# A change to a kernel

A Trainium2 kernel in raw Bass. Each change is traced through the code before it is run; then its result is given, and at the end why.

## The inputs

From the reference program:

~~~python
kernel_name = 'mk_seq_preln_d1_jaxref_r4_64e654'
~~~

The reference program's inputs, by name, type and shape:

~~~text
L0_attn_X: float32 [8, 2048, 256]
L0_attn_W_Q: float32 [256, 256]
L0_attn_W_K: float32 [256, 256]
L0_attn_W_V: float32 [256, 256]
L0_ffn_w_gate: float32 [704, 256]
L0_ffn_w_up: float32 [704, 256]
L0_ffn_w_down: float32 [256, 704]
~~~

## The kernel

This version passes the check below. Parts that the changes do not touch are left out, as marked.

~~~python
from contextlib import ExitStack
import numpy as np
import concourse.bass as bass
from concourse import mybir
F32 = mybir.dt.float32
F32R = mybir.dt.float32r
I32 = mybir.dt.int32
ALU = mybir.AluOpType
ACT = mybir.ActivationFunctionType
AX = mybir.AxisListType
P = 128
B, L, D = 8, 2048, 256
F = 704
KT = D // P
T = L // P
CH = 512
NC = L // CH
CT = CH // P
GAMMA, SCALE_BASE, EPS = 0.9, 512.0, 1e-5
ZERO_FROM = int(np.ceil(np.log(2.0 ** -126) / np.log(GAMMA)))
BAND = max(d for d in range(T) if d * P - (P - 1) < ZERO_FROM)
ND = 2 * BAND + 1
QB = 16
XB, HB = D // QB, F // QB
PIECES = [(0, 256), (256, 256), (512, F - 512)]
HK = -(-F // P)
HCOL = [min(k * P, F - P) for k in range(HK)]
WC = F * D // P
WB = WC // QB
MAGIC = 1.5 * 2.0 ** 22
EXPONENT = 0x7F800000
SIXTH = 1.0 / 6.0
BELOW = 1.0 - 2.0 ** -22
PASSES = ((0, 0), (0, 1), (1, 0))
PRIME = 3
RING = 3
XR = 4
W_SLOTS = 3
def band(t):
    return list(range(max(0, t - BAND), min(T, t + BAND + 1)))
def groups(t):
    bs = band(t)
    size = CT if 0 < t < T - 1 else CT - 1
    first = len(bs) % size or size
    return [bs[:first]] + [bs[i:i + size] for i in range(first, len(bs), size)]
# ... lines 46 to 49 left out
    def step(s, has, weights=False):
# ... lines 51 to 81 left out
def build(nc, X, WQ, WK, WV, WG, WU, WD, rot_tab, decay_tab, eye, out):
    first_plan, loop_plan, end_plan = plan_slots()
    NS0, NS = len(first_plan), len(loop_plan)
    assert NS % RING == 0
    NCH = B * NC
    with ExitStack() as ctx:
        def sb(name, shape, dt=F32):
            return ctx.enter_context(nc.sbuf_tensor(name, shape, dt))
        def sem(name):
# ... lines 91 to 124 stand in the diff
        aggr_pad = sb("aggr_pad", [P, 1])
        minus_half = sb("minus_half", [P, CT])
        smax, nmax = sb("smax", [P, 2]), sb("nmax", [P, 2])
        psum_row = sb("psum_row", [P, 2, 2])
# ... lines 129 to 139 stand in the diff
        pv_out, dn_out = acc[:, 0, :], acc[:, 1, :]
        t_bank = [ring[0], ring[1]]
        v_bank = [ring[2][:, :].rearrange("p (t d) -> p t d", t=2), acc[:, :, :]]
        ident_in, decay_in, wqkv_in = sem("ident_in"), sem("decay_in"), sem("wqkv_in")
        w_loaded = [sem(f"w_{n}_loaded") for n in ("gate", "up", "down")]
# ... lines 145 to 157 stand in the diff
        stored = [sem(f"stored{i}") for i in range(XR)]
        filled, hi_done, freed = sem("filled"), sem("hi_done"), sem("freed")
        scored, maxed, nmax_set, exped, summed, decayed = sem("scored"), sem("maxed"), sem("nmax_set"), sem("exped"), sem("summed"), sem("decayed")
        pv_done, dn_done, x1_done, y_done = sem("pv_done"), sem("dn_done"), sem("x1_done"), sem("y_done")
        ln2_step, ln2_var, ln2_rstd = sem("ln2_step"), sem("ln2_var"), sem("ln2_rstd")
        xq_step, xg_ready, xq_ready = sem("xq_step"), sem("xg_ready"), sem("xq_ready")
        x_levelled, h_levelled = sem("x_levelled"), sem("h_levelled")
        hq_step, hv_ready, hg_ready, hq_ready = sem("hq_step"), sem("hv_ready"), sem("hg_ready"), sem("hq_ready")
# ... lines 166 to 168 left out
        first, last = (0, 0, first_plan), (B - 1, NS0 + (B - 1) * NS, end_plan)
        def has(at, t):
            return t < T and (t >= 0 or at[2] is not first_plan)
        def tile(at, t):
            return at[0] * T + t
        def nth(at, *key):
            return at[1] + at[2][key]
        def bank(at, *key):
            before = 0 if at[2] is first_plan else NS0 if at[2] is loop_plan else NS0 + (B - 1) * NS
            return ring[(before + at[2][key]) % RING]
# ... lines 179 to 181 left out
        def blocks(ap):
            return ap.rearrange("p (b k) -> p b k", k=QB)
        def spread(ap, n):
            return ap.unsqueeze(2).to_broadcast([ap.shape[0], n, QB])
        def w_jobs(i):
            m, j = divmod(i, W_SLOTS)
            src = w_stage[m]
# ... lines 189 to 195 left out
            def to(piece):
                p0, w = PIECES[piece]
                return 2 * p0 + (w if up else 0)
            if j < KT:
                moves = [(r * P, src[:, r * D + j * P:r * D + (j + 1) * P]) for r in range(4)]
                return moves, [(0, P, n * 2 * P, 2 * P, lambda x, n=n: w_gu[x][:, j, to(n):to(n) + 2 * P]) for n in range(2)]
            moves = [(k * P, src[:, 4 * D + k * P:4 * D + (k + 1) * P]) for k in range(KT)] + [(KT * P, src[:, 5 * D:5 * D + P])]
            return moves, [(0, P, 0, 2 * P, lambda x: w_gu[x][:, :, to(2):to(2) + P]), (0, P, 2 * P, P, lambda x: w_gu[x][:, :, to(2) + P:to(2) + P + P // 2])]
        def w_view(ap, dst):
            return ap.rearrange("p (a n) -> p a n", a=dst.shape[1]) if len(dst.shape) == 3 else ap
# ... lines 206 to 212 stand in the diff
                rows = X[bass.ds(b * L + c * CH, CH), :].rearrange("(t p) d -> p t d", p=P)
# ... lines 214 to 223 stand in the diff
                if not keep:
                    sp.wait_ge(v_split, 2 * g + 2 + PRIME)
                    for x in range(2):
                        sp.dma_start(v_dram[to, c, x].rearrange("o p t d -> p (o t) d"), vals[x][:, tiles, :].bitcast(F32)).then_inc(v_out[c], 16)
# ... lines 228 to 265 stand in the diff
                sp.dma_start(x_res[:, t % XR, :], X[bass.ds(j * L + t * P, P), :]).then_inc(res_loaded[t % XR], 16)
            def store(j, t):
                sp.wait_ge(y_done, j * T + t + 1)
                sp.dma_start(out[bass.ds(j * L + t * P, P), :], x_res[:, t % XR, :]).then_inc(stored[t % XR], 16)
            def load_keys(j, c):
                sp.wait_ge(scored, 2 * (j * T + T - 1) + c // 2 + 1)
                for x in range(2):
                    sp.dma_start(keys[x][:, :, c * CH:(c + 1) * CH].bitcast(F32), k_dram[bass.ds(j + 1, 1), c, x].rearrange("o p k n -> p (o k) n")).then_inc(k_back[c], 16)
            def load_values(j, c):
                sp.wait_ge(pv_done, j * T + min(c * CT + CT - 1 + BAND, T - 1) + 1)
                for x in range(2):
                    sp.dma_start(vals[x][:, c * CT:(c + 1) * CT, :].bitcast(F32), v_dram[bass.ds(j + 1, 1), c, x].rearrange("o p t d -> p (o t) d")).then_inc(v_back[c], 16)
            def step(j, s, is_first, more):
# ... lines 279 to 288 stand in the diff
                        load_values(j, c)
                    if user >= T - 1 and s == 0 and not is_first:
                        load_values(j - 1, c)
# ... lines 292 to 305 stand in the diff
                for s in range(T):
                    step(j, s, False, True)
            for s in range(T):
                step(B - 1, s, False, False)
            for t in range(T - XR, T):
                store(B - 1, t)
            for i in range(XR):
                sp.wait_ge(stored[i], B * T // XR * 16)
        @block.tensor
        def _(pe):
# ... lines 316 to 323 left out
            def chunk_x(i, c):
                pe.wait_ge(xn_ready, i * NC + c + 1)
                for k in range(KT):
                    for t in range(CT):
                        mm = pe.transpose(t_bank[k][:, t * P:(t + 1) * P], x_in[c % 2][:, t, k * P:(k + 1) * P], ident[:])
                    mm.then_inc(xt_filled, 1)
            def chunk(i, c, following):
                g, x = i * NC + c, xT[c % 2]
                pe.wait_ge(xt_split, KT * g + KT)
                for o in range(4):
                    if o % 2 == 0:
                        pe.wait_ge(rotated, 2 * (g - 1) + o // 2 + 1 + PRIME)
# ... lines 336 to 341 left out
                for h in range(2):
                    pe.wait_ge(v_split, 2 * (g - 1) + h + 1 + PRIME)
# ... lines 344 to 354 left out
            for c in range(NC):
                chunk(B - 1, c, (B - 1, c + 1) if c + 1 < NC else None)
            def slot(at, *key):
                pe.wait_ge(freed, nth(at, *key) - (RING - 1) + PRIME)
                return bank(at, *key)
            def copied(at, *key):
# ... lines 361 to 367 stand in the diff
                    if o % 2 == 0 and (s or at[2] is not first_plan):
                        pe.wait_ge(exped, 2 * g - 1 + o // 2)
                    mm = product(score[:, o, :], lambda a, k: q_st[s % 2][:, a, k, :],
                                 lambda m, k: keys[m][:, k, o * CH:(o + 1) * CH], range(KT))
                    if o % 2:
                        mm.then_inc(scored, 1)
                    if o == 1:
                        attend_begun(at, s - 1)
            def weights(at, i):
                dst = slot(at, "w", i)
                pe.wait_ge(w_quant, i // W_SLOTS + 1)
# ... lines 379 to 398 left out
            def attend(at, t, meanwhile, later):
# ... lines 400 to 406 left out
                for g, bs in enumerate(gs):
# ... lines 408 to 412 left out
                    for kb in bs:
                        if at[2] is not first_plan and kb % CT == 0 and t == max(0, kb - BAND):
                            pe.wait_ge(v_back[kb // CT], batch * 32)
# ... lines 416 to 428 left out
            def h_transposed(at, t):
                if has(at, t):
                    pe.wait_ge(hq_ready, tile(at, t) + 1)
# ... lines 432 to 436 left out
            def gate_up(at, t):
                if has(at, t):
                    copied(at, "xqT", t)
                    for p, (p0, w) in enumerate(PIECES):
                        dst = slot(at, "gu", t, p)
                        product(dst[:, 0:2 * w], lambda a, k: xqT[a][:, k, :],
                                lambda m, k: w_gu[m][:, k, 2 * p0:2 * (p0 + w)], range(KT)).then_inc(filled, 1)
# ... lines 444 to 449 stand in the diff
                        pe.wait_ge(x1_done, tile(at, t + 3) + 1)
                    product(dn_out, lambda a, k: hT[a][:, k, :], lambda m, k: w_dn[m][:, k, :],
                            range(HK)).then_inc(dn_done, 1)
# ... lines 453 to 462 left out
            pe.wait_ge(rotated, 2 * NCH + PRIME)
            pe.wait_ge(v_split, 2 * NCH + PRIME)
            for s in range(T):
                step(first, s)
            with pe.Fori(1, B) as j:
                at = later(j)
                for s in range(T):
                    step(at, s)
            for s in range(T, T + 4):
# ... lines 472 to 482 stand in the diff
                    if i < 2:
                        dst = dst.rearrange("p (e i) -> p e i", e=2)
                    act.activation(dst, src, ACT.Copy).then_inc(wqkv_hi, 1)
            def normalised(i, c):
                g, x = i * NC + c, x_in[c % 2]
# ... lines 488 to 495 left out
            def chunk_x(i, c):
                for k in range(KT):
                    act.wait_ge(xt_filled, KT * (i * NC + c) + k + 1 + PRIME)
                    act.activation(xT[c % 2][0][:, k, :], t_bank[k][:], ACT.Copy).then_inc(xt_hi, 1)
            def chunk_k(i, c):
# ... lines 501 to 513 stand in the diff
                    act.wait_ge(v_filled, 2 * (i * NC + c) + h + 1)
                    act.activation(vals[0][:, c * CT + 2 * h:c * CT + 2 * h + 2, :], v_bank[h], ACT.Copy).then_inc(v_hi, 1)
            def chunk(i, c, following):
                if following:
# ... lines 518 to 524 stand in the diff
            with act.Fori(0, B - 1) as i:
                for c in range(NC):
# ... lines 527 to 532 left out
            def upper(dst, src, at, *key):
                act.wait_ge(filled, nth(at, *key) + 1)
                act.activation(dst, src, ACT.Copy).then_inc(hi_done, 1)
            def weights(at, i):
                act.wait_ge(filled, nth(at, "w", i) + 1)
                for p0, p1, col, n, dst in w_jobs(i)[1]:
                    op = act.activation(dst(0), w_view(bank(at, "w", i)[p0:p1, col:col + n], dst(0)), ACT.Copy)
                op.then_inc(hi_done, 1)
# ... lines 541 to 547 left out
            def h_transposed(at, t):
                if has(at, t):
                    for h, n in enumerate((CT, HK - CT)):
                        upper(hT[0][:, h * CT:h * CT + n, :].rearrange("p k t -> p (k t)"),
                              bank(at, "hT", t, h)[:, 0:n * P], at, "hT", t, h)
# ... lines 553 to 559 stand in the diff
                                   score[:, 2 * h:2 * h + 2, :], ACT.Exp, bias=nmax[:, s % 2:s % 2 + 1],
                                   accum_out=psum_row[:, s % 2, h:h + 1]).then_inc(exped, 1)
                act.wait_ge(exped, 2 * g + 2)
                act.activation(rsum[:, s % 2:s % 2 + 1], psum_row[:, s % 2, 0:1], ACT.Identity,
                               bias=psum_row[:, s % 2, 1:2]).then_inc(summed, 1)
# ... lines 565 to 577 stand in the diff
                x_transposed(at, s - 2)
                attend(at, s - 1, range(2, n - 1))
                if n > 2:
                    attend(at, s - 1, range(n - 1, n))
                h_transposed(at, s - 4)
# ... lines 583 to 588 stand in the diff
                at = later(j)
                for s in range(T):
# ... lines 591 to 593 left out
        @block.gpsimd
# ... lines 595 to 603 stand in the diff
            def add_keys(i, c):
                pool.wait_ge(rotated, 2 * (i * NC + c) + 1 + PRIME)
# ... lines 606 to 620 stand in the diff
                pool.wait_ge(w_levelled, n + 1)
                pool.tensor_tensor(blocks(w_stage[n]), blocks(w_stage[n]), spread(ws[n], WB), ALU.mult).then_inc(w_quant, 1)
            rstd_chunk(0, 0)
            rstd_chunk(0, 1)
            with pool.Fori(0, B - 1) as i:
                for c in range(NC):
# ... lines 627 to 648 stand in the diff
                                       decay[:, off:off + (k1 - k0) * P], ALU.mult).then_inc(decayed, 1)
            def x_quantised(at, t):
                if has(at, t):
                    pool.wait_ge(xg_ready, tile(at, t) + 1)
                    pool.tensor_tensor(xv[:], xv[:], xe[:], ALU.subtract).then_inc(x_levelled, 1)
                    if has(at, t - 1):
                        pool.wait_ge(filled, nth(at, "xqT", t - 1) + 1)
                    pool.wait_ge(x_levelled, tile(at, t) + 1)
                    pool.tensor_tensor(blocks(xq[:]), blocks(xv[:]), spread(xs[:], XB), ALU.mult).then_inc(xq_ready, 1)
# ... lines 658 to 680 stand in the diff
            with pool.Fori(1, B) as j:
# ... lines 682 to 687 left out
        def _(dve):
            def chain(done, first):
                n = [0]
                def then(instruction):
                    n[0] += 1
                    instruction.then_inc(done, 1)
                def wait():
                    dve.wait_ge(done, first + n[0])
                return then, wait, lambda: n[0]
            def scales(then, wait, am, s, rs):
                then(dve.tensor_scalar(s, am, SIXTH, 1e-12, ALU.mult, ALU.max))
                wait()
                then(dve.reciprocal(rs, s))
            def levels(then, wait, v, e, last, meanwhile=lambda i: None):
                then(dve.tensor_scalar(e.bitcast(I32), v.bitcast(I32), EXPONENT, None, ALU.bitwise_and))
                meanwhile(1)
                wait()
                then(dve.tensor_scalar(e, e, 1.0, MAGIC, ALU.max, ALU.mult))
                meanwhile(2)
                wait()
# ... lines 708 to 714 stand in the diff
                        hi, lo = (x.rearrange("p (e i) -> p e i", e=2) for x in (hi, lo))
                    dve.wait_ge(wqkv_hi, i * KT + k + 1)
                    dve.tensor_tensor(lo, src, hi.bitcast(F32), ALU.subtract).then_inc(wqkv_lo, 1)
            def normalise(i, c):
                g = i * NC + c
                dve.wait_ge(x_loaded[c % 2], (i * (NC // 2) + c // 2) * 16 + 16)
                for t in range(CT):
                    dve.bn_stats(st1[:, t, :], x_in[c % 2][:, t, :]).then_inc(ln1_stat, 1)
                dve.wait_ge(ln1_stat, g * (2 * CT) + CT)
# ... lines 724 to 726 left out
                dve.wait_ge(ln1_stat, g * (2 * CT) + 2 * CT)
                if c or not isinstance(i, int) or i:
                    dve.wait_ge(xn_ready, g)
                dve.tensor_scalar(nmean1[:], mv1[:, :, 0], -1.0, None, ALU.mult)
                dve.tensor_scalar(var1[:], mv1[:, :, 1], EPS, None, ALU.add).then_inc(ln1_var, 1)
            def chunk_x(i, c):
                for k in range(KT):
                    dve.wait_ge(xt_hi, KT * (i * NC + c) + k + 1)
# ... lines 735 to 743 stand in the diff
                dve.tensor_tensor(buf[:, 2, :], odd, cos, ALU.mult)
                dve.tensor_tensor(buf[:, 3, :], even, sin, ALU.mult).then_inc(rotated, 1)
            def rotate_keys(i, c):
                if c or not isinstance(i, int) or i:
                    dve.wait_ge(k_split, i * NC + c)
# ... lines 749 to 755 stand in the diff
                    tiles = slice(c * CT + 2 * h, c * CT + 2 * h + 2)
                    dve.wait_ge(v_hi, 2 * (i * NC + c) + h + 1)
                    dve.tensor_tensor(vals[1][:, tiles, :], v_bank[h], vals[0][:, tiles, :].bitcast(F32), ALU.subtract).then_inc(v_split, 1)
            def chunk_k(i, c):
                cols = slice(c * CH, (c + 1) * CH)
                dve.wait_ge(k_hi, i * NC + c + 1)
                dve.tensor_tensor(keys[1][:, :, cols], rot_k[:, 0:4:2, :], keys[0][:, :, cols].bitcast(F32),
                                  ALU.subtract).then_inc(k_split, 1)
            def weights(n):
                then, wait, count = chain(w_step, n * NSTEP_W)
                dve.wait_ge(w_loaded[n], 16)
                then(dve.tensor_reduce(wam, blocks(w_stage[n]), AX.X, ALU.max, apply_absolute_value=True))
                wait()
                scales(then, wait, wam, ws[n], wrs)
                wait()
                then(dve.tensor_tensor(blocks(w_stage[n]), blocks(w_stage[n]), spread(wrs, WB), ALU.mult))
                wait()
                if n:
                    dve.wait_ge(w_levelled, n)
# ... lines 775 to 781 stand in the diff
                for c in range(NC):
                    rotate_keys(i, c)
                    rotate_queries(i, c)
                    chunk_x(*((i, c + 1) if c + 1 < NC else (i + 1, 0)))
# ... lines 786 to 799 left out
            def lower(dst, src, hi, at, *key):
                dve.wait_ge(hi_done, nth(at, *key) + 1)
                dve.tensor_tensor(dst, src, hi.bitcast(F32), ALU.subtract).then_inc(freed, 1)
            def weights_lower(at, i):
                dve.wait_ge(hi_done, nth(at, "w", i) + 1)
                for p0, p1, col, n, dst in w_jobs(i)[1]:
                    op = dve.tensor_tensor(dst(1), w_view(bank(at, "w", i)[p0:p1, col:col + n], dst(1)), dst(0).bitcast(F32), ALU.subtract)
                op.then_inc(freed, 1)
            def maxima(at, s, h):
# ... lines 809 to 811 left out
                dve.wait_ge(scored, 2 * g + h + 1)
                dve.tensor_reduce(smax[:, h:h + 1], score[:, 2 * h:2 * h + 2, :], AX.XY, ALU.max).then_inc(maxed, 1)
                if h:
                    dve.wait_ge(maxed, 2 * g + 2)
                    dve.tensor_scalar(nmax[:, s % 2:s % 2 + 1], smax[:, 0:1], smax[:, 1:2], -1.0, ALU.max, ALU.mult).then_inc(nmax_set, 1)
# ... lines 817 to 829 left out
            def residual(at, t):
# ... lines 831 to 833 left out
                then, wait, count = chain(ln2_step, g * NSTEP_LN2)
# ... lines 835 to 847 left out
                dve.tensor_scalar(var2[:], mv2[:, 1:2], EPS, None, ALU.add).then_inc(ln2_var, 1)
                assert count() == NSTEP_LN2
            def x_scales(at, t, meanwhile):
# ... lines 851 to 855 left out
                then, wait, count = chain(xq_step, g * NSTEP_XQ)
# ... lines 857 to 861 left out
                wait()
                then(dve.tensor_reduce(xam[:], blocks(xv[:]), AX.X, ALU.max, apply_absolute_value=True))
                meanwhile(1)
                wait()
                scales(then, wait, xam[:], xs[:], xrs[:])
                meanwhile(2)
                assert count() == NSTEP_XQ - 3
            def x_levels(at, t, meanwhile):
# ... lines 870 to 873 left out
                then, wait, count = chain(xq_step, (tile(at, t) + 1) * NSTEP_XQ - 3)
                wait()
                then(dve.tensor_tensor(blocks(xv[:]), blocks(xv[:]), spread(xrs[:], XB), ALU.mult))
                meanwhile(0)
                wait()
                levels(then, wait, xv[:], xe[:], xg_ready, meanwhile)
                assert count() == 3
            def h_made(at, t, p):
# ... lines 882 to 908 stand in the diff
                    dve.wait_ge(dn_done, tile(at, t) + 1)
                    dve.tensor_tensor(x_res[:, t % XR, :], dn_out, x_res[:, t % XR, :], ALU.add).then_inc(y_done, 1)
            def step(at, s):
# ... lines 912 to 924 stand in the diff
                result(at, s - 4)
            for s in range(T):
                step(first, s)
            with dve.Fori(1, B) as j:
# ... lines 929 to 933 left out
def rotation_tables():
# ... lines 935 to 941 left out
    sin, cos, down = np.sin(angle), np.cos(angle), f(1.0) / scale
# ... lines 943 to 971 left out
~~~

## The check

Each version is built for the chip and then run in the instruction-level simulator with its race detector on. The run must end, and the outputs must be finite and agree with the reference within bounds. A version can fail by a data race, a semaphore race, a deadlock, NaN or inf, wrong values, a read of memory that it has not written, or a refusal by the build. The simulator fills memory that was never written with NaN and refuses most reads of bytes that still belong to an earlier tile. The race detector takes semaphore waits and drains, with what follows from them, as order. Queue order serves between TensorE's matmuls and transposes, except in the row-tile case below; on another engine it does not order a compute instruction's write after an earlier compute instruction's read, whatever the distance. It also counts as data races, when nothing orders them, two engines on one PSUM bank and 32-partition quadrant, reads included; two matmuls from different row tiles of one tiling mode into one bank and quadrant; and two Pool instructions in which different Q7 cores both read or both write the same 16 partitions, the cores being counted from each operand's start partition. A wait on an engine's compute instruction covers its earlier compute instructions. Most reads of SBUF or PSUM bytes last written under another tensor's name are refused, padding included.

## Change 1, to the kernel above

~~~diff
--- before.py
+++ after.py
@@ -91,34 +91,20 @@
             return ctx.enter_context(nc.semaphore(name))
         k_dram = nc.dram_tensor("k_dram", (B, NC, 2, P, KT, CH), F32, kind="Internal").ap()
         v_dram = nc.dram_tensor("v_dram", (B, NC, 2, P, CT, D), F32, kind="Internal").ap()
-        q_dram = nc.dram_tensor("q_dram", (B, NC, P, CT, 2, KT, P), F32, kind="Internal").ap()
+        q_dram = nc.dram_tensor("q_dram", (B, NC, P, KT, CH), F32, kind="Internal").ap()
         ident = sb("ident", [P, P])
-        decay = sb("decay", [P, ND * P])
-        w_in = [sb(f"w_in{i}", [P, KT, 3 * D], F32R) for i in range(2)]
-        w_gu = [sb(f"w_gu{i}", [P, KT, 2 * F], F32R) for i in range(2)]
-        w_dn = [sb(f"w_dn{i}", [P, HK, D], F32R) for i in range(2)]
         keys = [sb(f"keys{i}", [P, KT, L], F32R) for i in range(2)]
         vals = [sb(f"vals{i}", [P, T, D], F32R) for i in range(2)]
-        q_stage = sb("q_stage", [P, CT, 2, KT, P], F32R)
-        q_st = [sb(f"q_st{i}", [P, 2, KT, P], F32R) for i in range(2)]
-        xT0 = [sb(f"xT{i}", [P, KT, CH], F32R) for i in range(2)]
-        pT = [sb(f"pT{i}", [P, 2, CT * P], F32R) for i in range(2)]
-        xT = [xT0, pT]
-        tab = sb("tab", [P, 4, CH])
-        probs = sb("probs", [P, L])
-        rot_q = probs[:, :].rearrange("p (a n) -> p a n", a=4)
-        rot_k = sb("rot_k", [P, 4, CH])
-        h_buf = sb("h_buf", [P, 2 * F])
-        hv, he = (h_buf[:, i * F:(i + 1) * F] for i in range(2))
+        decay = sb("decay", [P, ND * P])
+        h_buf, hq_buf = [sb(f"h_buf{i}", [P, 2 * F]) for i in range(2)], sb("hq_buf", [P, 2 * F])
+        hv, he = ([x[:, i * F:(i + 1) * F] for x in h_buf] for i in range(2))
         silu = he
-        hq_buf = sb("hq_buf", [P, 2 * F])
         hq = [hq_buf[:, i * F:(i + 1) * F] for i in range(2)]
-        w_last = sb("w_last", [P, WC])
-        xqT = [sb(f"xqT{i}", [P, KT, P], F32R) for i in range(2)]
-        hT = [sb(f"hT{i}", [P, HK, P], F32R) for i in range(2)]
-        x_res = sb("x_res", [P, XR, D])
-        x_in = [sb("x_in", [P, CT, D]), x_res]
         xv, xe, xq = sb("xv", [P, D]), sb("xe", [P, D]), sb("xq", [P, D])
+        gate_in, down_in = sb("gate_in", [P, WC]), sb("down_in", [P, WC])
+        w_stage, w_exp = [gate_in[:, :], hq_buf[:, :], down_in[:, :]], h_buf[0][:, :]
+        wam, wrs = xv[:, 0:WB], xe[:, 0:WB]
+        ws = [xq[:, 0:WB], xq[:, P:P + WB], xv[:, P:P + WB]]
         st1, mv1, var1, rstd1 = sb("st1", [P, CT, 6]), sb("mv1", [P, CT, 2]), sb("var1", [P, CT]), sb("rstd1", [P, CT])
         nmean1 = sb("nmean1", [P, CT])
         st2, mv2, var2, rstd2 = sb("st2", [P, 6]), sb("mv2", [P, 2]), sb("var2", [P, 1]), sb("rstd2", [P, 1])
@@ -129,11 +115,26 @@
         zero, exp_ready = sb("zero", [P, 1]), sb("exp_ready", [P, 1])
         rsum, rinv = sb("rsum", [P, 2]), sb("rinv", [P, 1])
         xam, xs, xrs = (sb(n, [P, XB]) for n in ("xam", "xs", "xrs"))
-        ham, hs, hrs = (sb(n, [P, HB]) for n in ("ham", "hs", "hrs"))
-        w_stage = [decay[:, 0:WC], hq_buf[:, :], w_last[:, :]]
-        w_exp = h_buf[:, :]
-        wam, wrs = xv[:, 0:WB], xe[:, 0:WB]
-        ws = [xq[:, 0:WB], xq[:, P:P + WB], xv[:, P:P + WB]]
+        ham, hrs, hs = sb("ham", [P, HB]), sb("hrs", [P, HB]), [sb(f"hs{i}", [P, HB]) for i in range(2)]
+        with ExitStack() as early:
+            def sb1(name, shape, dt=F32):
+                return early.enter_context(nc.sbuf_tensor(name, shape, dt))
+            w_in = [sb1(f"w_in{i}", [P, KT, 3 * D], F32R) for i in range(2)]
+            xT = [[sb1(f"xT{i}{x}", [P, KT, CH], F32R) for x in range(2)] for i in range(2)]
+            tab = [sb1(f"tab{i}", [P, 4, CH]) for i in range(NC)]
+            x_in = [sb1(f"x_in{i}", [P, CT, D]) for i in range(2)]
+            rot_k, rot_q = sb1("rot_k", [P, 4, CH]), sb1("rot_q", [P, 4, CH])
+            q_stage = [sb1(f"q_stage{i}", [P, KT, CH]) for i in range(2)]
+        w_raw = rot_q[:, :, :].rearrange("p a n -> p (a n)")
+        w_gu = [sb(f"w_gu{i}", [P, KT, 2 * F], F32R) for i in range(2)]
+        w_dn = [sb(f"w_dn{i}", [P, HK, D], F32R) for i in range(2)]
+        probs = sb("probs", [P, L])
+        pT = [sb(f"pT{i}", [P, 2, CT * P], F32R) for i in range(2)]
+        q_raw = [sb(f"q_raw{i}", [P, KT, P]) for i in range(2)]
+        q_st = [sb(f"q_st{i}", [P, 2, KT, P], F32R) for i in range(2)]
+        xqT = [sb(f"xqT{i}", [P, KT, P], F32R) for i in range(2)]
+        hT = [sb(f"hT{i}", [P, HK, P], F32R) for i in range(2)]
+        x_res = sb("x_res", [P, XR, D])
         score = ctx.enter_context(nc.psum_tensor("score", [P, 4, CH], F32))
         ring = [ctx.enter_context(nc.psum_tensor(f"ring{i}", [P, CH], F32)) for i in range(RING)]
         acc = ctx.enter_context(nc.psum_tensor("acc", [P, 2, D], F32))
@@ -145,13 +146,14 @@
         constants_set, wqkv_hi, wqkv_lo = sem("constants_set"), sem("wqkv_hi"), sem("wqkv_lo")
         w_step, w_rounded, w_levelled, w_quant = sem("w_step"), sem("w_rounded"), sem("w_levelled"), sem("w_quant")
         x_loaded = [sem(f"x_loaded{i}") for i in range(2)]
-        tab_loaded = [sem(f"tab_{n}_loaded") for n in ("keys", "queries")]
+        tab_loaded = [sem(f"tab_loaded{i}") for i in range(NC)]
         ln1_stat, ln1_var, ln1_rstd, centred, xn_ready = sem("ln1_stat"), sem("ln1_var"), sem("ln1_rstd"), sem("centred"), sem("xn_ready")
         xt_filled, xt_hi, xt_split = sem("xt_filled"), sem("xt_hi"), sem("xt_split")
         proj_done, rotated, rot_added = sem("proj_done"), sem("rotated"), sem("rot_added")
         k_hi, k_split, q_hi, q_split = sem("k_hi"), sem("k_split"), sem("q_hi"), sem("q_split")
+        rows_zeroed = sem("rows_zeroed")
         v_filled, v_hi, v_split = sem("v_filled"), sem("v_hi"), sem("v_split")
-        k_out, v_out, q_out = [sem(f"k_out{i}") for i in range(NC)], [sem(f"v_out{i}") for i in range(NC)], sem("q_out")
+        k_out, v_out, q_out = [sem(f"k_out{i}") for i in range(NC)], [sem(f"v_out{i}") for i in range(NC)], [sem(f"q_out{i}") for i in range(2)]
         k_back, v_back = [sem(f"k_back{i}") for i in range(NC)], [sem(f"v_back{i}") for i in range(NC)]
         q_back = [sem(f"q_back{i}") for i in range(2)]
         res_loaded = [sem(f"res_loaded{i}") for i in range(4)]
@@ -206,7 +208,7 @@
         block = ctx.enter_context(nc.Block())
         @block.sync
         def _(sp):
-            for primed in (freed, rotated, xt_filled, v_split, q_out, *k_out, *v_out):
+            for primed in (freed, rotated, xt_filled, v_split, *k_out, *v_out, *q_out):
                 sp.sem_inc(primed, PRIME)
             def chunk_x(i, b, c, wait=True):
                 g = i * NC + c
@@ -214,10 +216,8 @@
                 if wait:
                     sp.wait_ge(xt_filled, KT * (g - 2) + KT + PRIME)
                 sp.dma_start(x_in[c % 2][:], rows).then_inc(x_loaded[c % 2], 16)
-            def chunk_tab(i, c, h, wait=True):
-                if wait:
-                    sp.wait_ge(rotated, 2 * (i * NC + c - 1) + h + 1 + PRIME)
-                sp.dma_start(tab[:, 2 * h:2 * h + 2, :], rot_tab[:, 2 * h:2 * h + 2, c * CH:(c + 1) * CH]).then_inc(tab_loaded[h], 16)
+            def chunk_tab(c):
+                sp.dma_start(tab[c][:], rot_tab[:, :, c * CH:(c + 1) * CH]).then_inc(tab_loaded[c], 16)
             def spill(i, b, c, keep=False):
                 g = i * NC + c
                 cols, tiles, to = slice(c * CH, (c + 1) * CH), slice(c * CT, (c + 1) * CT), bass.ds(b, 1)
@@ -228,38 +228,37 @@
                     sp.wait_ge(k_split, g + 1)
                     for x in range(2):
                         sp.dma_start(k_dram[to, c, x].rearrange("o p k n -> p (o k) n"), keys[x][:, :, cols].bitcast(F32)).then_inc(k_out[c], 16)
-                sp.wait_ge(q_split, g + 1)
-                sp.dma_start(q_dram[to, c].rearrange("o p t x k n -> p (o t x k n)"), q_stage[:].rearrange("p t x k n -> p (t x k n)").bitcast(F32)).then_inc(q_out, 16)
+                sp.wait_ge(rot_added, 2 * g + 2)
+                sp.dma_start(q_dram[to, c].rearrange("o p k n -> p (o k) n"), q_stage[c % 2][:]).then_inc(q_out[c % 2], 16)
             sp.dma_start(ident[:], eye).then_inc(ident_in, 16)
             chunk_x(0, 1, 0, False)
             for i, w in enumerate((WQ, WK, WV)):
-                sp.dma_start(probs[:, i * KT * D:(i + 1) * KT * D].rearrange("p (k n) -> p k n", k=KT),
+                sp.dma_start(w_raw[:, i * KT * D:(i + 1) * KT * D].rearrange("p (k n) -> p k n", k=KT),
                              w.rearrange("(k p) n -> p k n", p=P)).then_inc(wqkv_in, 16)
             chunk_x(0, 1, 1, False)
-            for h in range(2):
-                chunk_tab(0, 0, h, False)
-            for i, w in enumerate((WG, WU, WD)):
-                sp.dma_start(w_stage[i], w).then_inc(w_loaded[i], 16)
+            chunk_tab(0)
+            for c in range(1, NC):
+                chunk_tab(c)
+            chunk_x(0, 1, 2)
+            sp.dma_start(decay[:], decay_tab).then_inc(decay_in, 16)
             def chunks(i, b, following):
                 for c in range(NC):
-                    if c + 2 < NC:
-                        chunk_x(i, b, c + 2)
+                    if c + 3 < NC:
+                        chunk_x(i, b, c + 3)
                     elif following is not None:
-                        chunk_x(i + 1, following, c + 2 - NC)
-                    for h in range(2):
-                        if c + 1 < NC:
-                            chunk_tab(i, c + 1, h)
-                        elif following is not None:
-                            chunk_tab(i + 1, 0, h)
+                        chunk_x(i + 1, following, c + 3 - NC)
                     spill(i, b, c, following is None)
             with sp.Fori(0, B - 2) as i:
                 chunks(i, i + 1, i + 2)
             chunks(B - 2, B - 1, 0)
+            for i, w in enumerate((WG, WU, WD)):
+                sp.dma_start(w_stage[i], w).then_inc(w_loaded[i], 16)
             chunks(B - 1, 0, None)
-            def load_q(j, t, wait=True):
+            def load_q(j, t, more, wait=True):
                 if wait:
-                    sp.wait_ge(scored, 2 * (j * T + t - 2) + 2)
-                sp.dma_start(q_st[t % 2][:].rearrange("p x k n -> p (x k n)").bitcast(F32), q_dram[bass.ds(j, 1), t // CT, :, t % CT].rearrange("o p x k n -> p (o x k n)")).then_inc(q_back[t % 2], 16)
+                    sp.wait_ge(q_split, j * T + t - 1)
+                src = q_dram[bass.ds(j + t // T if more else j, 1), t % T // CT, :, :, t % CT * P:(t % CT + 1) * P]
+                sp.dma_start(q_raw[t % 2][:], src.rearrange("o p k n -> p (o k) n")).then_inc(q_back[t % 2], 16)
             def load_x(j, t, wait=True):
                 if wait:
                     sp.wait_ge(stored[t % XR], (j * (T // XR) + t // XR) * 16)
@@ -279,10 +278,8 @@
                 if s == T - 1 and more:
                     for c in range(NC):
                         load_keys(j, c)
-                if s + 2 < T:
-                    load_q(j, s + 2)
-                elif more:
-                    load_q(j + 1, s + 2 - T)
+                if s + 2 <= T or more:
+                    load_q(j, s + 2, more)
                 for c in range(NC):
                     user = c * CT + CT - 1 + BAND
                     if user + 1 == s and more:
@@ -292,14 +289,15 @@
                 if s >= XR or not is_first:
                     store(j, s - XR)
                 load_x(j, s, s >= XR or not is_first)
-            sp.wait_ge(q_out, NCH * 16 + PRIME)
-            load_q(0, 0, False)
-            load_q(0, 1, False)
+            sp.wait_ge(v_split, 2 * NCH + PRIME)
+            for x in q_out:
+                sp.wait_ge(x, NCH // 2 * 16 + PRIME)
+            sp.wait_ge(rotated, 2 * NCH + PRIME)
+            load_q(0, 0, True, False)
+            load_q(0, 1, True, False)
             for c in range(NC):
                 sp.wait_ge(k_out[c], (B - 1) * 32 + PRIME)
                 sp.wait_ge(v_out[c], (B - 1) * 32 + PRIME)
-            sp.wait_ge(freed, nth(first, "w", W_SLOTS - 1) + 1 + PRIME)
-            sp.dma_start(decay[:], decay_tab).then_inc(decay_in, 16)
             for s in range(T):
                 step(0, s, True, True)
             with sp.Fori(1, B - 1) as j:
@@ -361,7 +359,7 @@
                 pe.wait_ge(freed, nth(at, *key) + 1 + PRIME)
             def scores(at, s):
                 g = tile(at, s)
-                pe.wait_ge(q_back[s % 2], (at[0] * (T // 2) + s // 2) * 16 + 16)
+                pe.wait_ge(q_split, g + 1)
                 for o in range(4):
                     if s == 0 and at[2] is not first_plan:
                         pe.wait_ge(k_back[o], at[0] * 32)
@@ -444,6 +442,8 @@
             def down(at, t):
                 if has(at, t):
                     copied(at, "hT", t, 1)
+                    if t == 0 and at[2] is first_plan:
+                        pe.wait_ge(rows_zeroed, 2)
                     if has(at, t - 1):
                         pe.wait_ge(y_done, tile(at, t))
                     if has(at, t + 3):
@@ -472,11 +472,11 @@
                 step(last, s)
         @block.scalar
         def _(act):
-            act.wait_ge(constants_set, 4)
+            act.wait_ge(constants_set, 2)
             act.wait_ge(wqkv_in, 48)
             for i in range(3):
                 for k in range(KT):
-                    src = probs[:, (i * KT + k) * D:(i * KT + k + 1) * D]
+                    src = w_raw[:, (i * KT + k) * D:(i * KT + k + 1) * D]
                     if i < 2:
                         src = src.rearrange("p (i e) -> p e i", e=2)
                     dst = w_in[0][:, k, i * D:(i + 1) * D]
@@ -501,13 +501,6 @@
                 act.wait_ge(k_out[c], i * 32 + PRIME)
                 act.wait_ge(rot_added, 2 * (i * NC + c) + 1)
                 act.activation(keys[0][:, :, c * CH:(c + 1) * CH], rot_k[:, 0:4:2, :], ACT.Copy).then_inc(k_hi, 1)
-            def chunk_q(i, c):
-                g = i * NC + c
-                act.wait_ge(q_out, g * 16 + PRIME)
-                act.wait_ge(rot_added, 2 * g + 2)
-                for k in range(KT):
-                    op = act.activation(q_stage[:, :, 0, k, :], rot_q[:, 2 * k, :].rearrange("p (t n) -> p t n", t=CT), ACT.Copy)
-                op.then_inc(q_hi, 1)
             def chunk_v(i, c):
                 act.wait_ge(v_out[c], i * 32 + PRIME)
                 for h in range(2):
@@ -518,7 +511,6 @@
                     chunk_x(*following)
                 chunk_k(i, c)
                 chunk_v(i, c)
-                chunk_q(i, c)
             normalised(0, 0)
             chunk_x(0, 0)
             normalised(0, 1)
@@ -553,7 +545,7 @@
             def exponentials(at, s):
                 g = tile(at, s)
                 if s == 0 and at[2] is first_plan:
-                    act.wait_ge(q_split, NCH)
+                    act.wait_ge(rot_added, 2 * NCH)
                 act.wait_ge(nmax_set, g + 1)
                 for h in range(2):
                     act.activation(probs[:, h * 2 * CH:(h + 1) * 2 * CH].rearrange("p (j n) -> p j n", j=2),
@@ -565,13 +557,21 @@
             def gate(at, t):
                 if has(at, t):
                     for p, (p0, w) in enumerate(PIECES):
-                        if p == 0 and (t or at[2] is not first_plan):
-                            act.wait_ge(h_levelled, tile(at, t))
+                        if p == 0 and has(at, t - 2):
+                            act.wait_ge(h_levelled, tile(at, t) - 1)
                         act.wait_ge(filled, nth(at, "gu", t, p) + 1)
-                        act.activation(silu[:, p0:p0 + w], bank(at, "gu", t, p)[:, 0:w], ACT.Silu).then_inc(hi_done, 1)
+                        act.activation(silu[t % 2][:, p0:p0 + w], bank(at, "gu", t, p)[:, 0:w], ACT.Silu).then_inc(hi_done, 1)
                     act.activation(exp_ready[:], zero[:], ACT.Exp)
+            def queries(at, s):
+                g = tile(at, s)
+                act.wait_ge(q_back[s % 2], (at[0] * (T // 2) + s // 2) * 16 + 16)
+                if s > 1 or at[2] is not first_plan:
+                    act.wait_ge(scored, 2 * g - 2)
+                act.activation(q_st[s % 2][:, 0, :, :], q_raw[s % 2][:], ACT.Copy).then_inc(q_hi, 1)
             def step(at, s):
                 n = len(groups((s - 1) % T)) if has(at, s - 1) else 0
+                if s < T:
+                    queries(at, s + 1)
                 attend(at, s - 1, range(min(n, 2)))
                 for i in ((range(4), range(4, 9))[s] if at[2] is first_plan and s < 2 else ()):
                     weights(at, i)
@@ -583,6 +583,8 @@
                 if s < T:
                     exponentials(at, s)
                 gate(at, s - 2)
+            act.wait_ge(v_split, 2 * NCH + PRIME)
+            queries(first, 0)
             for s in range(T):
                 step(first, s)
             with act.Fori(1, B) as j:
@@ -595,9 +597,7 @@
         def _(pool):
             pool.memset(minus_half[:], -0.5).then_inc(constants_set, 1)
             pool.memset(zero[:], 0.0).then_inc(constants_set, 1)
-            for i in range(2):
-                pool.memset(w_dn[i][0:HK * P - F, HK - 1, :].bitcast(F32), 0.0).then_inc(constants_set, 1)
-            pool.wait_ge(constants_set, 4)
+            pool.wait_ge(constants_set, 2)
             def rstd_chunk(i, c):
                 pool.wait_ge(ln1_var, i * NC + c + 1)
                 pool.tensor_tensor(rstd1[:], var1[:], minus_half[:], ALU.pow).then_inc(ln1_rstd, 1)
@@ -606,15 +606,11 @@
                 pool.tensor_tensor(rot_k[:, 0, :], rot_k[:, 0, :], rot_k[:, 1, :], ALU.subtract)
                 pool.tensor_tensor(rot_k[:, 2, :], rot_k[:, 2, :], rot_k[:, 3, :], ALU.add).then_inc(rot_added, 1)
             def add_queries(i, c):
-                pool.wait_ge(rotated, 2 * (i * NC + c) + 2 + PRIME)
-                pool.tensor_tensor(rot_q[:, 0, :], rot_q[:, 0, :], rot_q[:, 1, :], ALU.subtract)
-                pool.tensor_tensor(rot_q[:, 2, :], rot_q[:, 2, :], rot_q[:, 3, :], ALU.add).then_inc(rot_added, 1)
-            def split_queries(i, c):
-                pool.wait_ge(q_hi, i * NC + c + 1)
-                for k in range(KT):
-                    op = pool.tensor_tensor(q_stage[:, :, 1, k, :], rot_q[:, 2 * k, :].rearrange("p (t n) -> p t n", t=CT),
-                                            q_stage[:, :, 0, k, :].bitcast(F32), ALU.subtract)
-                op.then_inc(q_split, 1)
+                g = i * NC + c
+                pool.wait_ge(q_out[c % 2], (i * (NC // 2) + c // 2) * 16 + PRIME)
+                pool.wait_ge(rotated, 2 * g + 2 + PRIME)
+                pool.tensor_tensor(q_stage[c % 2][:, 0, :], rot_q[:, 0, :], rot_q[:, 1, :], ALU.subtract)
+                pool.tensor_tensor(q_stage[c % 2][:, 1, :], rot_q[:, 2, :], rot_q[:, 3, :], ALU.add).then_inc(rot_added, 1)
             def weights(n):
                 pool.wait_ge(w_rounded, n + 1)
                 pool.tensor_tensor(w_stage[n], w_stage[n], w_exp, ALU.subtract).then_inc(w_levelled, 1)
@@ -627,22 +623,29 @@
                     add_keys(i, c)
                     add_queries(i, c)
                     rstd_chunk(*((i, c + 2) if c + 2 < NC else (i + 1, c + 2 - NC)))
-                    split_queries(i, c)
             for c in range(NC):
                 add_keys(B - 1, c)
                 add_queries(B - 1, c)
                 if c + 2 < NC:
                     rstd_chunk(B - 1, c + 2)
-                split_queries(B - 1, c)
                 if c < 3:
                     weights(c)
+            pool.wait_ge(v_split, 2 * NCH + PRIME)
+            for i in range(2):
+                pool.memset(w_dn[i][0:HK * P - F, HK - 1, :].bitcast(F32), 0.0).then_inc(rows_zeroed, 1)
+            def queries(at, s):
+                g = tile(at, s)
+                pool.wait_ge(q_hi, g + 1)
+                pool.tensor_tensor(q_st[s % 2][:, 1, :, :], q_raw[s % 2][:], q_st[s % 2][:, 0, :, :].bitcast(F32), ALU.subtract).then_inc(q_split, 1)
             def rstd_tile(at, t):
                 if has(at, t):
                     pool.wait_ge(ln2_var, tile(at, t) + 1)
                     pool.tensor_tensor(rstd2[:], var2[:], minus_half[:, 0:1], ALU.pow).then_inc(ln2_rstd, 1)
-            def decays(at, s):
+            def decays(at, s, meanwhile):
                 pool.wait_ge(exped, 2 * tile(at, s) + 2)
-                for bs in groups(s):
+                for g, bs in enumerate(groups(s)):
+                    if g == 2:
+                        meanwhile()
                     k0, k1 = bs[0], bs[-1] + 1
                     off = (k0 - s + BAND) * P
                     pool.tensor_tensor(probs[:, k0 * P:k1 * P], probs[:, k0 * P:k1 * P],
@@ -658,23 +661,27 @@
             def h_scaled(at, t):
                 if has(at, t):
                     pool.wait_ge(hq_step, (tile(at, t) + 1) * NSTEP_HQ - 2)
-                    pool.tensor_tensor(blocks(hv), blocks(hv), spread(hrs[:], HB), ALU.mult).then_inc(hv_ready, 1)
+                    pool.tensor_tensor(blocks(hv[t % 2]), blocks(hv[t % 2]), spread(hrs[:], HB), ALU.mult).then_inc(hv_ready, 1)
             def h_quantised(at, t):
                 if has(at, t):
                     g = tile(at, t)
                     pool.wait_ge(hg_ready, g + 1)
-                    pool.tensor_tensor(hv, hv, he, ALU.subtract).then_inc(h_levelled, 1)
+                    pool.tensor_tensor(hv[t % 2], hv[t % 2], he[t % 2], ALU.subtract).then_inc(h_levelled, 1)
                     if has(at, t - 2):
                         pool.wait_ge(dn_done, g - 1)
                     pool.wait_ge(h_levelled, g + 1)
-                    pool.tensor_tensor(blocks(hq[t % 2]), blocks(hv), spread(hs[:], HB), ALU.mult).then_inc(hq_ready, 1)
+                    pool.tensor_tensor(blocks(hq[t % 2]), blocks(hv[t % 2]), spread(hs[t % 2][:], HB), ALU.mult).then_inc(hq_ready, 1)
             def step(at, s):
+                if s < T:
+                    queries(at, s + 1)
+                if s < T:
+                    decays(at, s, lambda: rstd_tile(at, s - 1))
+                else:
+                    rstd_tile(at, s - 1)
                 h_quantised(at, s - 3)
-                if s < T:
-                    decays(at, s)
-                rstd_tile(at, s - 1)
                 x_quantised(at, s - 1)
                 h_scaled(at, s - 2)
+            queries(first, 0)
             pool.wait_ge(decay_in, 16)
             for s in range(T):
                 step(first, s)
@@ -708,7 +715,7 @@
                 dve.scalar_tensor_tensor(v, v, BELOW, e, ALU.mult, ALU.add).then_inc(last, 1)
             for i in range(3):
                 for k in range(KT):
-                    src = probs[:, (i * KT + k) * D:(i * KT + k + 1) * D]
+                    src = w_raw[:, (i * KT + k) * D:(i * KT + k + 1) * D]
                     hi, lo = (w_in[x][:, k, i * D:(i + 1) * D] for x in range(2))
                     if i < 2:
                         src = src.rearrange("p (i e) -> p e i", e=2)
@@ -735,9 +742,9 @@
                     dve.tensor_tensor(xT[c % 2][1][:, k, :], t_bank[k][:], xT[c % 2][0][:, k, :].bitcast(F32), ALU.subtract).then_inc(xt_split, 1)
             def rotate(i, c, h, buf):
                 g = i * NC + c
-                dve.wait_ge(tab_loaded[h], g * 16 + 16)
+                dve.wait_ge(tab_loaded[c], 16)
                 dve.wait_ge(proj_done, 2 * g + h + 1)
-                cos, sin = tab[:, 2 * h, :], tab[:, 2 * h + 1, :]
+                cos, sin = tab[c][:, 2 * h, :], tab[c][:, 2 * h + 1, :]
                 even, odd = score[:, 2 * h, :], score[:, 2 * h + 1, :]
                 dve.tensor_tensor(buf[:, 0, :], even, cos, ALU.mult)
                 dve.tensor_tensor(buf[:, 1, :], odd, sin, ALU.mult)
@@ -749,7 +756,7 @@
                 rotate(i, c, 0, rot_k)
             def rotate_queries(i, c):
                 if c or not isinstance(i, int) or i:
-                    dve.wait_ge(q_split, i * NC + c)
+                    dve.wait_ge(rot_added, 2 * (i * NC + c))
                 rotate(i, c, 1, rot_q)
             def chunk_v(i, c):
                 for h in range(2):
@@ -775,7 +782,7 @@
                 levels(then, wait, w_stage[n], w_exp, w_rounded)
                 assert count() == NSTEP_W
             normalise(0, 0)
-            dve.wait_ge(constants_set, 4)
+            dve.wait_ge(constants_set, 2)
             normalise(0, 1)
             chunk_x(0, 0)
             with dve.Fori(0, B - 1) as i:
@@ -882,27 +889,27 @@
                 if has(at, t):
                     p0, w = PIECES[p]
                     dve.wait_ge(hi_done, nth(at, "gu", t, p) + 1)
-                    if p == 0 and has(at, t - 1):
-                        dve.wait_ge(hq_ready, tile(at, t))
-                    dve.tensor_tensor(hv[:, p0:p0 + w], silu[:, p0:p0 + w], bank(at, "gu", t, p)[:, w:2 * w], ALU.mult).then_inc(freed, 1)
+                    if p == 0 and has(at, t - 2):
+                        dve.wait_ge(hq_ready, tile(at, t) - 1)
+                    dve.tensor_tensor(hv[t % 2][:, p0:p0 + w], silu[t % 2][:, p0:p0 + w], bank(at, "gu", t, p)[:, w:2 * w], ALU.mult).then_inc(freed, 1)
             def h_scales(at, t, part):
                 if not has(at, t):
                     return
                 first = tile(at, t) * NSTEP_HQ
                 if part == 0:
                     dve.wait_ge(freed, nth(at, "gu", t, len(PIECES) - 1) + 1 + PRIME)
-                    dve.tensor_reduce(ham[:], blocks(hv), AX.X, ALU.max, apply_absolute_value=True).then_inc(hq_step, 1)
+                    dve.tensor_reduce(ham[:], blocks(hv[t % 2]), AX.X, ALU.max, apply_absolute_value=True).then_inc(hq_step, 1)
                 elif part == 1:
                     dve.wait_ge(hq_step, first + 1)
-                    dve.tensor_scalar(hs[:], ham[:], SIXTH, 1e-12, ALU.mult, ALU.max).then_inc(hq_step, 1)
+                    dve.tensor_scalar(hs[t % 2][:], ham[:], SIXTH, 1e-12, ALU.mult, ALU.max).then_inc(hq_step, 1)
                 else:
                     dve.wait_ge(hq_step, first + 2)
-                    dve.reciprocal(hrs[:], hs[:]).then_inc(hq_step, 1)
+                    dve.reciprocal(hrs[:], hs[t % 2][:]).then_inc(hq_step, 1)
             def h_levels(at, t):
                 if has(at, t):
                     then, wait, count = chain(hq_step, (tile(at, t) + 1) * NSTEP_HQ - 2)
                     dve.wait_ge(hv_ready, tile(at, t) + 1)
-                    levels(then, wait, hv, he, hg_ready)
+                    levels(then, wait, hv[t % 2], he[t % 2], hg_ready)
                     assert count() == 2
             def result(at, t):
                 if has(at, t):
@@ -912,13 +919,13 @@
                 n = len(groups((s - 1) % T)) if has(at, s - 1) else 0
                 maxima(at, s, 0)
                 attend(at, s - 1, range(min(n, 2)))
-                h_levels(at, s - 3)
                 maxima(at, s, 1)
                 for i in ((range(4), range(4, 9))[s] if at[2] is first_plan and s < 2 else ()):
                     weights_lower(at, i)
                 x_transposed(at, s - 2)
                 attend(at, s - 1, range(2, n))
                 h_transposed(at, s - 4)
+                h_levels(at, s - 3)
                 residual(at, s - 1)
                 x_scales(at, s - 1, lambda p: h_made(at, s - 2, p))
                 x_levels(at, s - 1, lambda i: h_scales(at, s - 2, i))
~~~

### Trace

1. Hunks in order.
 - Allocation: `q_dram` becomes unsplit `(B, NC, P, KT, CH)`. `h_buf` and `hs` are doubled. `gate_in` and `down_in` are new. An `early` stack holds `w_in`, `xT`, `tab`, `x_in`, `rot_k`, `rot_q` and `q_stage`, and closes before `w_gu` through `x_res` are allocated.
 - Semaphores: per-chunk `tab_loaded`, `rows_zeroed`, two `q_out`.
 - SP: tables loaded once, x prefetch one chunk earlier, weights loaded before `chunks(B - 1, ...)`, raw query loads.
 - PE: `scores` waits `q_split`; the first `down` waits `rows_zeroed`.
 - ACT: `chunk_q` removed, `queries` added, `gate` waits one tile less.
 - Pool: query adds go into `q_stage`; memset moved; `queries`; step reordered.
 - DVE: table and rotation waits, parity on hv/he/hs, `h_levels` moved later.

2. Space. Per partition in bytes, kept tensors: ident 512, keys 32768, vals 32768, decay 15*512 = 7680, h_buf 11264, hq_buf 5632, xv/xe/xq 3072, gate_in and down_in 11264, small ones near 1500; about 106500. Early: 12288 + 16384 + 32768 + 8192 + 16384 + 8192 = 94208. The sum is near 200700, against about 208 KiB = 212992 usable, so more than 11 KiB is spare. The late group sums to 69632, below 94208.

3. Overlay, with offsets from the early base if the late group is laid down in order. `w_gu` (0–22528) covers `w_in`, `xT[0]` and part of `xT[1]`. `w_dn0` covers the rest of `xT[1]`. `w_dn1`, `probs`, `pT` and `q_raw` cover tab0–tab2. `q_st`, `xqT` and part of `hT0` cover tab3. The rest of `hT` covers x_in0, and `x_res` covers x_in1. `rot_k`, `rot_q` and `q_stage` are covered by nothing. Does every first late write follow the last early access?

4. SP writes `q_raw` and `x_res` after `sp.wait_ge(v_split, 2 * NCH + PRIME)` and `sp.wait_ge(rotated, 2 * NCH + PRIME)`. The last `v_split` is DVE's, after `v_hi` (ACT) and `v_filled` (PE), so all transposes of x_in and all reads of xT and w_in are behind it. `rotated` covers the table reads. ACT repeats the `v_split` wait, and its `queries(first, 0)` waits `q_back`, which SP raises only after the `rotated` wait; q_st, xqT and hT over tab3 follow from that. DVE's lower halves wait `hi_done` from ACT, hence cover DVE's own old reads too. The Pool memset of `w_dn` waits the same `v_split`; tab0 is used only at c = 0, earlier on DVE. These writes are ordered.

5. Zero rows: memset covers partitions 0 to 63 of block 5 in both `w_dn`. The old wait of 4 on `constants_set` becomes 2 everywhere printed, matching two increments. PE reads the block first in `down`, behind `pe.wait_ge(rows_zeroed, 2)`. The weight jobs' code for `w_dn` is left out; the old form zeroed the rows once beforehand and relied on those jobs sparing them.

6. `w_raw` is a view of `rot_q`, 1536 of 2048 floats, so the name agrees. DVE's first `rotate` into it waits `proj_done`, which needs the projections and so the split weights; the PE start lines that take `wqkv_lo` are left out.

7. Phase-one queries. `add_queries` for g waits `q_out[c % 2] >= (i*2 + c//2)*16 + 3`: at i=0, c=0 that is 3 (primed); c=2: 19, after spill 0; i=1, c=0: 35, after spills 0 and 2. Spill waits `rot_added 2g+2`, so one DMA at a time is open per semaphore. DVE's rewrite of rot_q waits `rot_added >= 2g`, both adds of g-1. The final total per semaphore is 16*16+3, matching `NCH // 2 * 16 + PRIME`.

8. Could the earlier prefetch jam SP? Initially `chunk_x(0,1,2)` waits xt_filled 5, chunk 0 transposed; the tables and QKV weights are already issued. At c=0, chunk 3 waits 7, chunk 1 transposed. At c=1, (1,0) waits chunk 2; at c=2 chunk 3; at c=3 chunk 4. Each needs add_queries only up to the preceding chunk: chunk 3 transposes need Pool's rstd at c=1, whose add uses q_out[1] = 3; add_queries(2) needs spill 0, issued at SP's c=0; add_queries(3) needs spill 1, issued before SP's c=2 is finished. No circle. Batch order 1..7,0 is kept: `chunks(B - 2, B - 1, 0)` prefetches batch 0's three chunks, then c=0 of the last call fetches chunk 3.

9. Moved weight loads: gate_in, hq_buf and down_in have no earlier user, and decay has its own bytes. DVE waits `w_loaded[n]`, issued after spills of B-2 whose DVE work is all earlier. `w_exp` is h_buf[0]; `gate` reaches it after `filled`, behind w_quant and so Pool's reads.

10. Query ring. Load of tile g waits `q_split >= g-1`, so tile g-2's raw reads by ACT and Pool are over. ACT's write waits `scored >= 2g-2`, so PE has read tile g-2, and PE had waited for Pool's split of it. At g=2 the wait is 2; at g=16 (s=16, j=0) it is 30 and q_back[0] is 8*16+16 = 144, the ninth even load. At the very end s=T-2 with `more` false still passes `s + 2 <= T`, loading a dummy (t % T = 0, batch B-1), which the last `queries(at, T)` consumes with threshold 64*16+16. Odd tiles get no extra load and no extra wait.

11. Values: q_raw is [P, KT, P] from `q_dram[..., t % CT * P ...]`, chunk `t % T // CT`; hi is an F32R copy, lo is the subtraction, the same split as before. Pool operands are all SBUF.

12. Does `queries` at the head of a step deadlock? ACT step s needs tile s+1, loaded in SP step s-1, whose predecessor blocks at most on y_done of tile s-6 and pv of s-3, both from step s-2. At SP s=15, `load_keys` waits scored of tile 15, which needs, among others, q_split of tile 15 from Pool step 14 and exped of tile 14 from ACT step 14; load of tile 17 follows and serves step 0 of the next batch.

13. `meanwhile()` runs only if a third group exists. t=0 and 15: 8 blocks of size 3 give 2,3,3. t=1: 1,4,4. t=4: 4,4,4. t=7: 3,4,4,4. All have at least three, so `rstd_tile` is never dropped; s >= T takes the else branch.

14. Is that rstd wait circular? It needs residual(s-1) on DVE, which follows attend(s-1), using decays(s-1), and h_levels(s-3), using hv_ready from Pool step s-1. Nothing there needs decays(s) or h_quantised(s-3). The latter is now late, but `gate(s-2)` asks h_levelled for tile s-4 and `h_made` asks hq_ready for tile s-4, both Pool step s-1.

15. Parity buffers: hv[t%2] and hs[t%2] are last read by Pool's h_quantised(t-2); h_made waits `hq_ready >= tile - 1`, exactly that. silu[t%2] = he[t%2] is last read by the h_levelled subtraction of t-2, which `gate` waits for. Single `hrs` is safe since h_levels(s-3) waits hv_ready before h_scales(s-2). hq_step still counts three scales, then two levels per tile.

16. Weighing: no printed line yields a fault. The riskiest access is the late tensors over tab3 and x_in; `sp.wait_ge(rotated, 2 * NCH + PRIME)` with the `v_split` waits closes it. The forecast is a pass, the residue being left-out lines and deadlock in the reordered steps.

Verdict before the run: it passes the check (chance of passing: 83 in 100).

### Result

The version passed the check.

## Why change 1 passed

A near version failed with a semaphore race:

~~~text
SemaphoreRace: Pool (I-8403) waits for semaphore $146 q_out >= 35, which can be met by SP (I-128) (incremented it to 35) and also by SP (I-170) (incremented it to 51): on hardware the wait may pass after either.
~~~

From that version to this one (the hunks that bear on the fault; 10 others are left out):

~~~diff
--- before.py
+++ after.py
@@ -154,5 +154,5 @@
         rows_zeroed = sem("rows_zeroed")
         v_filled, v_hi, v_split = sem("v_filled"), sem("v_hi"), sem("v_split")
-        k_out, v_out, q_out = [sem(f"k_out{i}") for i in range(NC)], [sem(f"v_out{i}") for i in range(NC)], sem("q_out")
+        k_out, v_out, q_out = [sem(f"k_out{i}") for i in range(NC)], [sem(f"v_out{i}") for i in range(NC)], [sem(f"q_out{i}") for i in range(2)]
         k_back, v_back = [sem(f"k_back{i}") for i in range(NC)], [sem(f"v_back{i}") for i in range(NC)]
         q_back = [sem(f"q_back{i}") for i in range(2)]
@@ -209,7 +209,6 @@
         @block.sync
         def _(sp):
-            for primed in (freed, rotated, xt_filled, v_split, *k_out, *v_out):
+            for primed in (freed, rotated, xt_filled, v_split, *k_out, *v_out, *q_out):
                 sp.sem_inc(primed, PRIME)
-            sp.sem_inc(q_out, 16 + PRIME)
             def chunk_x(i, b, c, wait=True):
                 g = i * NC + c
@@ -231,5 +230,5 @@
                         sp.dma_start(k_dram[to, c, x].rearrange("o p k n -> p (o k) n"), keys[x][:, :, cols].bitcast(F32)).then_inc(k_out[c], 16)
                 sp.wait_ge(rot_added, 2 * g + 2)
-                sp.dma_start(q_dram[to, c].rearrange("o p k n -> p (o k) n"), q_stage[c % 2][:]).then_inc(q_out, 16)
+                sp.dma_start(q_dram[to, c].rearrange("o p k n -> p (o k) n"), q_stage[c % 2][:]).then_inc(q_out[c % 2], 16)
             sp.dma_start(ident[:], eye).then_inc(ident_in, 16)
             chunk_x(0, 1, 0, False)
@@ -607,5 +608,5 @@
             def add_queries(i, c):
                 g = i * NC + c
-                pool.wait_ge(q_out, (g - 1) * 16 + 16 + PRIME)
+                pool.wait_ge(q_out[c % 2], (i * (NC // 2) + c // 2) * 16 + PRIME)
                 pool.wait_ge(rotated, 2 * g + 2 + PRIME)
                 pool.tensor_tensor(q_stage[c % 2][:, 0, :], rot_q[:, 0, :], rot_q[:, 1, :], ALU.subtract)
~~~

The weak place is the double-buffered `q_stage`: two query spills can be in flight at once. In the near version both incremented one `q_out`, primed to 19. Spill 0 takes it to 35 and spill 1 to 51. Pool's `pool.wait_ge(q_out, (g - 1) * 16 + 16 + PRIME)` at g = 2 is the wait for 35, meant to show that spill 0 has read `q_stage[0]`. But the query DMA of spill 1 waits for `rot_added` 4, and SP's waits before it, on `xt_filled`, `v_split` and `k_split`, do not need spill 0's end either, so nothing holds it until spill 0 has finished. The message names exactly these two increments, SP I-128 and SP I-170, for that wait.

This version has one `q_out` per slot: `.then_inc(q_out[c % 2], 16)`, with `pool.wait_ge(q_out[c % 2], (i * (NC // 2) + c // 2) * 16 + PRIME)`. At g = 2 Pool waits for 19 on `q_out[0]`. Spill 2, the next increment there, needs `sp.wait_ge(rot_added, 2 * g + 2)`, and that increment comes from the `add_queries` standing behind Pool's wait. So one DMA is open per semaphore.

The rule is the skill page's on DMA semaphores, and the message agrees: engines finish independently, so with two slots in flight on one semaphore a wait for part of their total does not show which has finished; a wait for one slot alone is made sound here by giving each slot its own semaphore. The kernel before the change had one `q_stage`, and `chunk_q` waited for `q_out` before refilling it. How the near version behaves on a chip was not run.

The trace in hindsight. The forecast was right. Step 7 decided it: it ran the `q_out` waits as 3, 19 and 35, and found "one DMA at a time is open per semaphore", the property that the near version lacked. Step 3 assumed that the late tensors lie in order from the early base. Step 5 left the `w_dn` jobs, and step 6 the PE start lines, to code not printed. The pass settles, for the simulator, the doubts over the overlay, the zero rows and a jam in the reordered steps.

To carry over. When a DMA's buffer is doubled, check whether its completion semaphore must be doubled too: run the reuse wait and ask whether a second DMA on the same semaphore can be issued before the first has been waited for.
